# Embedding lookup, pairwise bilinear field interactions and a three-layer MLP

A Trainium2 kernel in raw Bass, and a series of changes to it. Each change is traced through the code, then its result is given.

The kernel handles 512 samples in four parts of 128. The gpsimd queue gathers embedding rows by indirect DMA into the slots of `rows`, while part 0's field pairs 12 to 15 are looked up on PE with one-hot matmuls. PE transposes the rows through the three rotating slots of the PSUM tensor `left`, DVE copies them to `xt`, and PE then multiplies them by the pair weights into `left`, where DVE takes each group and multiplies it by the other fields. The products are summed by PE selector matmuls, ACT, DVE or Pool, collected in `zsum`, copied with the dense context into `z`, and passed through three layers. `STEPS` fixes the program order on PE and DVE, and semaphores such as `rows_loaded`, `left_done`, `left_taken`, `folded` and `z_done` order the engines against each other.

## The inputs

The reference program's inputs, by name, type and shape:

~~~text
dense_ctx: float32 [512, 16]
ids: int32 [512, 32]
tbl_0: float32 [1250, 64]
tbl_1: float32 [12500, 64]
tbl_2: float32 [125000, 64]
tbl_3: float32 [12500, 64]
tbl_4: float32 [1000, 64]
tbl_5: float32 [1250, 64]
tbl_6: float32 [1000, 64]
tbl_7: float32 [1000, 64]
tbl_8: float32 [1250, 64]
tbl_9: float32 [12500, 64]
tbl_10: float32 [12500, 64]
tbl_11: float32 [1250, 64]
tbl_12: float32 [12500, 64]
tbl_13: float32 [125000, 64]
tbl_14: float32 [1000, 64]
tbl_15: float32 [125000, 64]
tbl_16: float32 [1000, 64]
tbl_17: float32 [12500, 64]
tbl_18: float32 [1000, 64]
tbl_19: float32 [12500, 64]
tbl_20: float32 [1000, 64]
tbl_21: float32 [12500, 64]
tbl_22: float32 [1250, 64]
tbl_23: float32 [1250, 64]
tbl_24: float32 [1000, 64]
tbl_25: float32 [1250, 64]
tbl_26: float32 [1000, 64]
tbl_27: float32 [1250, 64]
tbl_28: float32 [1000, 64]
tbl_29: float32 [1250, 64]
tbl_30: float32 [1000, 64]
tbl_31: float32 [1000, 64]
W_top1: float32 [512, 512]
b_top1: float32 [512]
W_top2: float32 [512, 256]
b_top2: float32 [256]
W_top3: float32 [256, 1]
L0_rec_W: float32 [496, 64, 64]
~~~

## The kernel

This version passes the check below.

~~~python
from contextlib import ExitStack
import numpy as np
import concourse.bass as bass
from concourse import mybir
ALU = mybir.AluOpType
ACT = mybir.ActivationFunctionType
AXIS = mybir.AxisListType
F32 = mybir.dt.float32
I32 = mybir.dt.int32
U32 = mybir.dt.uint32
B, F, D = 512, 32, 64
P = 128
H1, H2 = 512, 256
BT = B // P
NP = F // 2
BANK = 512
GU = 4
PARTS = BT
PB = P
HOT_FIELDS = [4, 6, 7, 14, 16, 18, 20, 24]
FIELDS = [f for f in range(F) if f not in HOT_FIELDS] + HOT_FIELDS
HOT_FROM = NP - len(HOT_FIELDS) // 2
HOT_ROWS, HOT_PER = 1024, 8
HOT_P = HOT_ROWS // HOT_PER
def units(n, *ms):
    return [(n, m) for m in ms]
GROUPS = [
    units(1, 0, None) + units(2, 0, 1),
    units(3, 0, 1, 2, None),
    units(14, 0, 1, 2, 3),
    units(15, 0, 1, 2, 3),
    units(4, 0, 1, 2, 3),
    units(5, 0, 1, 2, 3),
    units(5, 4, None) + units(6, 4, 5),
    units(6, 0, 1, 2, 3),
    units(7, 4, 5, 6, None),
    units(7, 0, 1, 2, 3),
    units(14, 4, 5, 6, 7),
    units(15, 4, 5, 6, 7),
    units(8, 0, 1, 2, 3),
    units(8, 4, 5, 6, 7),
    units(9, 0, 1, 2, 3),
    units(9, 4, 5, 6, 7),
    units(10, 0, 1, 2, 3),
    units(9, 8, None) + units(10, 8, 9),
    units(10, 4, 5, 6, 7),
    units(11, 8, 9, 10, None),
    units(11, 0, 1, 2, 3),
    units(11, 4, 5, 6, 7),
    units(14, 8, 9, 10, 11),
    units(15, 8, 9, 10, 11),
    units(12, 0, 1, 2, 3),
    units(12, 4, 5, 6, 7),
    units(12, 8, 9, 10, 11),
    units(13, 0, 1, 2, 3),
    units(13, 4, 5, 6, 7),
    units(13, 8, 9, 10, 11),
    units(13, 12, None) + units(14, 12, 13),
    units(15, 12, 13, 14, None),
]
NG = len(GROUPS)
ORDER = [
    "t1 h14 h15 h12 2A h13 t4 3A 31C 30C 24A t5 4A t0 28A t6 t3 t8 t7 t2 7C 0C t9 13D t10 12A 10C 6C 18C 5A 8C r4 "
    "s0.13 t11 27C 22A 21A 11C 16C 14C r4 23A 17C 25C 1C 29A 20C r4 26A 19C +t12-15 9A 15D +t4-7 s0.15",
    "11C 31C 8C r4 4A t0-3 2A 3A 6C 28A r1 f0 22A t8-11 7C 26A z0 15C 27C 14C r4 5A 23A 17C 20C 30C 0C r4 12A 10C "
    "24A 19C 25C 16C r4 9A 13C +t0-3 1C +t12-15 21A 18D 29A +t4-7 s1.18",
    "10C 30C r4 28A 3A 31C 25C r2 f1 z1 5A t8-11 23A 2A 27D a0.0 22A 14C 7C 19C 9A 16C r4 s2.27 13P 21A 18C a0.2 "
    "24A 15D 26A 1C 11C 20C r4 s2.15 0C 12A 17C 8C 6C r4 4A +t12-15 29A +t8-11",
    "23A t4-7 21A 19C 10P a0.1 t0-3 29A 15P 31C 1C 17C r4 26A 14P 2A 20P a0.3 4A 3A 27P 13D f2 11D s3.13 22A 5A "
    "z2 b0 16P 8C c0 9A 7P a1.2 a1.1 28A a1.3 18P 25P a1.0 0C 12A 6C 30C r4 s3.11 24A r4 e3 y3 b1 d2 c1",
    "r0 f3 z3 a2.0 a2.1 a2.2 a2.3 b2 c2",
]
def steps():
    out = []
    for part, line in enumerate(ORDER):
        for word in line.split():
            at = part + word.count("+")
            kind, rest = word.lstrip("+")[0], word.lstrip("+")[1:]
            if kind == "h":
                out.append(("hot", at, int(rest)))
            elif kind == "t":
                ends = [int(n) for n in rest.split("-")]
                out.append(("turn", at, ends[0], ends[-1] - ends[0] + 1))
            elif kind == "r":
                out.append(("reduce", int(rest)))
            elif kind == "s":
                out.append(("sum",) + tuple(int(n) for n in rest.split(".")))
            elif kind == "f":
                out.append(("fold", int(rest)))
            elif kind == "z":
                out.append(("z", int(rest)))
            elif kind in "eyd":
                out.append(({"e": "early fold", "y": "early z", "d": "early l1"}[kind], int(rest)))
            elif kind == "a":
                out.append(("l1",) + tuple(int(k) for k in rest.split(".")))
            elif kind in "bc":
                out.append((f"l{2 + (kind == 'c')}", int(rest)))
            else:
                out.append(("main", at, int(word[:-1]), word[-1]))
    return out
STEPS = steps()
WAY = {step[1:3]: step[3] for step in STEPS if step[0] == "main"}
SEQ = [step[:3] if step[0] == "main" else step for step in STEPS
       if step[0] in ("hot", "turn", "main", "l1", "l2", "l3")]
SLOT = {item: i for i, item in enumerate(SEQ)}
LEFT_BUFS = 3
LAST = PARTS - 1
LAST_SPAN = 2
def places():
    place, before = {}, {}
    free = list(range(LEFT_BUFS))
    had = [None] * LEFT_BUFS
    for step in STEPS:
        item = step[:3] if step[0] == "main" else step
        if step[0] == "early l1":
            place[step] = free.pop(0)
            before[step] = had[place[step]]
        elif step[:2] == ("l1", LAST_SPAN):
            place[item], before[item] = place["early l1", LAST_SPAN], None
        elif item in SLOT:
            s = free.pop(0)
            free.append(s)
            place[item], before[item] = s, had[s]
            had[s] = item
    return place, before
SLOT_OF, BEFORE = places()
TURN_OF = {(item[1], item[2] + i): item for item in SEQ if item[0] == "turn" for i in range(item[3])}
TURN_OF.update({item[1:]: item for item in SEQ if item[0] == "hot"})
MAINS = [item[1:] for item in SEQ if item[0] == "main"]
GOES = {way: [at for at in MAINS if WAY[at] == way] for way in "CADP"}
HALVED = [at for at in MAINS if WAY[at] in "PQ"]
DVE_SUMS = [step[1:] for step in STEPS if step[0] == "sum"]
COLS_TO = [sum(p <= part for p, _ in GOES["C"]) for part in range(PARTS)]
NACT = len(GOES["A"]) // PARTS
ACT_GROUPS = [g for part, g in GOES["A"] if part == 0]
W_ORDER = [g for part, g in MAINS if part == 0]
GATHERS = [[0, 1, 2, 3, 4, 5, 6, 7, 8, 9, 10, 11], [2, 12, 7, 13, 15, 14, 3, 6, 5, 4, 10, 1, 0, 8, 11, 9], [6, 2, 4, 3, 15,
           1, 12, 13, 0, 14, 7, 5, 10, 8, 11, 9], [10, 2, 9, 4, 0, 15, 6, 13, 12, 14, 11, 8, 5, 7, 3, 1]]
INSIDE = [g for g in range(NG) if any(m is None for _, m in GROUPS[g])]
LATEST = [g for part, g in reversed(MAINS) if part == LAST and g not in ACT_GROUPS + INSIDE][:16 - NACT]
FIRST = ACT_GROUPS + LATEST
SECOND = [g for g in range(NG) if g not in FIRST]
PLACE = {g: (c, q) for c, gs in enumerate([FIRST, SECOND]) for q, g in enumerate(gs)}
NZ = 4
def z_place(g, half, i, o):
    c, q = PLACE[g]
    return 32 * (2 * (i % 2) + half) + 2 * q + o, 2 * c + i // 2
FOLDED = [[k for k in range(NZ) if any(WAY[part, g] != "C" and PLACE[g][0] == k // 2 for g in range(NG))]
          for part in range(PARTS)]
EARLY = STEPS.index(("early fold", LAST))
assert all(step[0] != "main" or step[2] in FIRST for step in STEPS[EARLY:]) and 2 in FOLDED[LAST]
assert all(step[0] != "main" or step[1] < LAST or step[3] != "C" or step[2] in SECOND for step in STEPS[:EARLY])
STARTS = {next(at for at in GOES["C"] if at[0] == part): part for part in range(PARTS)}
LATE_COLS = [step[1:3] for step in STEPS[EARLY:] if step[0] == "main" and step[3] == "C"]
if LATE_COLS:
    STARTS[LATE_COLS[0]] = LAST + 1
COL_BUFS = 8
ACT_BUFS = 6
DVE_BUFS = 2
POOL_BUFS = 2
ROW_BUFS = 2
SPANS = [slice(0, 2 * PB), slice(2 * PB, 3 * PB), slice(3 * PB, 4 * PB)]
def moving_of(unit, half):
    n, m = unit
    if m is None:
        return n - 1 + half
    return n
def moved(n, m):
    return [n - 1, n] if m is None else [n]
def pair_index(i, j):
    return i * F - i * (i + 1) // 2 + (j - i - 1)
def runs(group):
    out = []
    for i, (n, m) in enumerate(group):
        if m is not None and out and out[-1][3] == n and out[-1][2] is not None:
            out[-1][1] += 1
        else:
            out.append([i, 1, m, n])
    return out
def build(nc, a):
    ctx = ExitStack()
    with ctx:
        def sb(name, shape, dt=F32):
            return ctx.enter_context(nc.sbuf_tensor(name, shape, dt))
        def sem(name):
            return ctx.enter_context(nc.semaphore(name))
        ident = sb("ident", [P, P])
        selector = sb("selector", [P, 62])
        ids = sb("ids", [P, BT, F], I32)
        rows = sb("rows", [P, ROW_BUFS, NP, 2, D])
        xt = sb("xt", [P, 2, NP, PB])
        w = sb("w", [P, NG, GU, P])
        prod_col = sb("prod_col", [P, COL_BUFS, 2, GU, PB])
        prod_act = sb("prod_act", [P, ACT_BUFS, 16, D])
        prod_dve = sb("prod_dve", [P, DVE_BUFS, 16, D])
        dense = sb("dense", [P, 2, B])
        sums = sb("sums", [P, 2, NZ * P])
        prod_pool = sb("prod_pool", [P, POOL_BUFS, 16, D])
        z = sb("z", [P, NZ, B])
        w1 = sb("w1", [P, NZ, H1])
        w2 = sb("w2", [P, H1 // P, H2])
        w3 = sb("w3", [P, H2 // P])
        b1 = sb("b1", [P, H1 // P])
        b2 = sb("b2", [P, H2 // P])
        h1 = sb("h1", [P, H1 // P, 2 * PB])
        h2 = sb("h2", [P, H2 // P, 2 * PB])
        y = sb("y", [1, B])
        row_no = sb("row_no", [HOT_P, HOT_PER], I32)
        row_cast = sb("row_cast", [HOT_P, HOT_PER])
        hot_ids = sb("hot_ids", [P, len(HOT_FIELDS)], I32)
        hot_cast = sb("hot_cast", [P, len(HOT_FIELDS)])
        hot = prod_col[:HOT_P].rearrange("p c h u b -> p (c h u b)").rearrange("p (f k b) -> p f k b", k=HOT_PER, b=PB)
        hot_tables = [t[:HOT_P, i, :].rearrange("p (k d) -> p k d", d=D) for t in (z, w1) for i in range(NZ)]
        left = ctx.enter_context(nc.psum_tensor("left", [P, LEFT_BUFS, 2 * BANK], F32))
        zsum = ctx.enter_context(nc.psum_tensor("zsum", [P, BANK], F32))
        acc = ctx.enter_context(nc.psum_tensor("acc", [P, BANK], F32))
        ids_loaded = sem("ids_loaded")
        hot_ids_loaded = sem("hot_ids_loaded")
        tables_loaded = [sem(f"tables_loaded{n}") for n in range(HOT_FROM, NP)]
        row_no_ready = sem("row_no_ready")
        hot_casts = sem("hot_casts")
        ids_spread = sem("ids_spread")
        hot_made = sem("hot_made")
        rows_loaded = [[sem(f"rows_loaded{s}_{n}") for n in range(NP)] for s in range(ROW_BUFS)]
        w_loaded = [sem(f"w_loaded{c}") for c in range(NG)]
        dense_zero = sem("dense_zero")
        dense_loaded = sem("dense_loaded")
        mlp_loaded = sem("mlp_loaded")
        ident_zero = sem("ident_zero")
        ident_ready = sem("ident_ready")
        selector_zero = sem("selector_zero")
        selector_ready = sem("selector_ready")
        left_done = sem("left_done")
        left_taken = sem("left_taken")
        reduce_done = sem("reduce_done")
        act_added = sem("act_added")
        act_summed = sem("act_summed")
        dve_summed = sem("dve_summed")
        pool_halved = sem("pool_halved")
        pool_summed = sem("pool_summed")
        sums_zero = sem("sums_zero")
        folded = sem("folded")
        z_done = sem("z_done")
        y_stored = sem("y_stored")
        def cols(part):
            return slice(PB * part, PB * part + PB)
        def slot(item):
            return left[:, SLOT_OF[item], :]
        def spread(i):
            return (zsum, acc)[i // 4][:HOT_P, PB * (i % 4):PB * (i % 4) + PB]
        def zsums(pair):
            return zsum[:, 2 * PB * pair:2 * PB * pair + 2 * PB]
        def block_at(k):
            return BANK * (k // 2) + PB * (k % 2)
        def sums_of(part, g):
            c, q = PLACE[g]
            a = sums[:, part % 2, 2 * P * c:2 * P * c + 2 * P]
            return a.rearrange("p (u h r) -> p h u r", u=GU, h=2)[:, :, :, 2 * q:2 * q + 2]
        def gathers(part, n):
            return sum(p % ROW_BUFS == part % ROW_BUFS for p in range(part + 1)) - (
                n >= HOT_FROM and part % ROW_BUFS == 0)
        def count(order, part):
            return sum(p <= part for p, _ in order)
        def summed(part, g):
            way = WAY[part, g]
            if way == "A":
                return act_added, GOES["A"].index((part, g)) + 1
            if way == "P":
                return pool_summed, GOES["P"].index((part, g)) + 1
            return dve_summed, DVE_SUMS.index((part, g)) + 1
        block = ctx.enter_context(nc.Block())
        @block.sync
        def _(sp):
            sp.dma_start(hot_ids[:], a["hot_ids"]).then_inc(hot_ids_loaded, 16)
            sp.dma_start(ids[:], a["ids"].rearrange("(t p) f -> p t f", p=P)).then_inc(ids_loaded, 16)
            for i, f in enumerate(HOT_FIELDS):
                sp.dma_start(hot_tables[i], a[f"tbl_{f}"].rearrange("(p k) d -> p k d", k=HOT_PER)
                             ).then_inc(tables_loaded[i // 2], 16)
            for k, g in enumerate(W_ORDER):
                if k >= 10:
                    sp.wait_ge(rows_loaded[0][GATHERS[0][min((k - 10) // 2 + 1, HOT_FROM - 1)]], 32)
                sp.dma_start(w[:, g, :, :], a["pair_w"][g]).then_inc(w_loaded[g], 16)
            sp.wait_ge(dense_zero, 1)
            for r, u in a["dense_rows"]:
                k = a["dense_rows"].index((r, u))
                sp.dma_start(dense[r:r + 1, u, :], a["dense_t"][k:k + 1, :]).then_inc(dense_loaded, 16)
            sp.wait_ge(left_taken, max(SLOT[item] for item in SEQ if item[0] == "hot") + 1)
            for dst, name in ((w1, "w_top1"), (w2, "w_top2"), (w3, "w_top3"), (b1, "b_top1"), (b2, "b_top2")):
                sp.dma_start(dst[:], a[name]).then_inc(mlp_loaded, 16)
            for i, span in enumerate(SPANS):
                sp.wait_ge(left_taken, SLOT["l3", i] + 1)
                sp.dma_start(a["out"][span, :].rearrange("b o -> o b"), y[:, span]).then_inc(y_stored, 16)
            sp.wait_ge(y_stored, 16 * len(SPANS))
        @block.gpsimd
        def _(pool):
            pool.memset(ident[:], 0.0).then_inc(ident_zero, 1)
            pool.wait_ge(ident_zero, 1)
            pool.affine_select(out=ident[:], in_=ident[:], compare_op=ALU.not_equal, fill=1.0, base=0,
                               pattern=[[-1, P]], channel_multiplier=1).then_inc(ident_ready, 1)
            pool.iota(row_no[:], pattern=[[1, HOT_PER]], base=0, channel_multiplier=HOT_PER).then_inc(row_no_ready, 1)
            pool.wait_ge(ids_loaded, 16)
            for part in range(PARTS):
                if part >= ROW_BUFS:
                    pool.wait_ge(left_taken, max(SLOT["main", part - ROW_BUFS, g] for g in range(NG)) + 1)
                for n in GATHERS[part]:
                    for h in range(2):
                        f = FIELDS[2 * n + h]
                        pool.indirect_dma_start(
                            out=rows[:, part % ROW_BUFS, n, h, :], out_offset=None,
                            in_=a[f"tbl_{f}"],
                            in_offset=bass.IndirectOffsetOnAxis(ap=ids[:, part, f:f + 1].bitcast(U32), axis=0),
                        ).then_inc(rows_loaded[part % ROW_BUFS][n], 16)
            if HALVED:
                pool.wait_ge(sums_zero, 1)
            halved = 0
            for i, (part, g) in enumerate(HALVED):
                pool.wait_ge(left_taken, SLOT["main", part, g] + 1)
                prod = prod_pool[:, i % POOL_BUFS, :, :]
                width = D // 2
                while width > (1 if WAY[part, g] == "P" else D // 8):
                    pool.tensor_tensor(prod[:, :, :width], prod[:, :, :width], prod[:, :, width:2 * width], ALU.add
                                       ).then_inc(pool_halved, 1)
                    halved += 1
                    if width > D // 4 or WAY[part, g] == "P":
                        pool.wait_ge(pool_halved, halved)
                    width //= 2
                if WAY[part, g] == "P":
                    if part >= 2:
                        pool.wait_ge(folded, part - 1)
                    last = prod.rearrange("p (h u o) d -> p h u o d", h=2, o=2)
                    pool.tensor_tensor(sums_of(part, g), last[:, :, :, :, 0], last[:, :, :, :, 1], ALU.add
                                       ).then_inc(pool_summed, 1)
        @block.scalar
        def _(act):
            act.wait_ge(sums_zero, 1)
            act.wait_ge(hot_made, len(HOT_FIELDS))
            for part in range(PARTS):
                if part:
                    act.wait_ge(act_summed, part)
                for j, g in enumerate(g for p, g in GOES["A"] if p == part):
                    act.wait_ge(left_taken, SLOT["main", part, g] + 1)
                    for e in range(16):
                        half, i, o = e // 8, e // 2 % 4, e % 2
                        k = 64 * i + 32 * half + 2 * PLACE[g][1] + o
                        p = prod_act[:, (NACT * part + j) % ACT_BUFS, e, :]
                        op = act.activation(p, p, ACT.Copy, accum_out=acc[:, k:k + 1])
                    op.then_inc(act_added, 1)
                if part >= 2:
                    act.wait_ge(folded, part - 1)
                act.wait_ge(act_added, NACT * (part + 1))
                act.activation(sums[:, part % 2, :2 * P].rearrange("p (k r) -> p k r", r=32)[:, :, :2 * NACT],
                               acc[:, :2 * P].rearrange("p (k r) -> p k r", r=32)[:, :, :2 * NACT],
                               ACT.Copy).then_inc(act_summed, 1)
        @block.vector
        def _(dve):
            dve.memset(selector[:], 0.0).then_inc(selector_zero, 1)
            dve.wait_ge(selector_zero, 1)
            dve.memset(selector[0:D, 30:31], 1.0)
            dve.memset(selector[D:P, 31:32], 1.0).then_inc(selector_ready, 1)
            dve.memset(dense[:], 0.0).then_inc(dense_zero, 1)
            dve.memset(sums[:], 0.0).then_inc(sums_zero, 1)
            dve.wait_ge(row_no_ready, 1)
            dve.tensor_copy(row_cast[:], row_no[:]).then_inc(hot_casts, 1)
            dve.wait_ge(hot_ids_loaded, 16)
            dve.tensor_copy(hot_cast[:], hot_ids[:]).then_inc(hot_casts, 1)
            for i in range(len(HOT_FIELDS)):
                if i == 0:
                    dve.wait_ge(hot_casts, 2)
                if i % 4 == 0:
                    dve.wait_ge(ids_spread, min(i + 4, len(HOT_FIELDS)))
                dve.tensor_tensor(hot[:, i, :, :], spread(i).unsqueeze(1).to_broadcast([HOT_P, HOT_PER, PB]),
                                  row_cast[:].unsqueeze(2).to_broadcast([HOT_P, HOT_PER, PB]), ALU.is_equal
                                  ).then_inc(hot_made, 1)
            def take_hot(item):
                _, part, n = item
                dve.tensor_copy(xt[:, part, n, :], slot(item)[:, :PB]).then_inc(left_taken, 1)
            def take_turned(item):
                _, part, n, count = item
                dve.tensor_copy(xt[:, part % 2, n:n + count, :].rearrange("p n b -> p (n b)"), slot(item)[:, :PB * count]
                                ).then_inc(left_taken, 1)
            def take_row_group(item):
                _, part, g = item
                n, m = GROUPS[g][0]
                way = WAY[part, g]
                ring, bufs, order = {"A": (prod_act, ACT_BUFS, GOES["A"]), "D": (prod_dve, DVE_BUFS, GOES["D"]),
                                     "P": (prod_pool, POOL_BUFS, HALVED), "Q": (prod_pool, POOL_BUFS, HALVED)}[way]
                i = order.index((part, g))
                if i >= bufs:
                    dve.wait_ge(*summed(*order[i - bufs]))
                out = ring[:, i % bufs, :, :]
                for k in range(m, m + GU):
                    if SLOT[TURN_OF[part, k]] > SLOT[item]:
                        dve.wait_ge(rows_loaded[part % ROW_BUFS][k], 32 * gathers(part, k))
                other = rows[:, part % ROW_BUFS, m:m + GU, :, :].rearrange("p m h d -> p (m h d)")
                dve.tensor_tensor(out.rearrange("p (h j) d -> p h (j d)", h=2),
                                  slot(item).rearrange("p (h j) -> p h j", h=2),
                                  other.unsqueeze(1).to_broadcast([P, 2, BANK]), ALU.mult).then_inc(left_taken, 1)
            def take_col_group(item):
                _, part, g = item
                c = GOES["C"].index((part, g))
                if c >= COL_BUFS:
                    dve.wait_ge(reduce_done, c - COL_BUFS + 1)
                turned = max(SLOT[TURN_OF[part, k]] for n, m in GROUPS[g] for k in moved(n, m))
                others = max([SLOT[TURN_OF[part, m]] for n, m in GROUPS[g] if m is not None])
                if others > turned:
                    dve.wait_ge(left_taken, others + 1)
                out = prod_col[:, c % COL_BUFS, :, :, :]
                inp = slot(item).rearrange("p (h u b) -> p h u b", h=2, b=PB)
                for i, count, m, n in runs(GROUPS[g]):
                    if m is None:
                        op = dve.tensor_tensor(out[:, :, i, :], inp[:, :, i, :], xt[:, part % 2, n - 1:n + 1, :],
                                               ALU.mult)
                    else:
                        other = xt[:, part % 2, m:m + count, :].unsqueeze(1).to_broadcast([P, 2, count, PB])
                        op = dve.tensor_tensor(out[:, :, i:i + count, :], inp[:, :, i:i + count, :], other, ALU.mult)
                op.then_inc(left_taken, 1)
            def take_l1(item):
                _, i, k = item
                n = SPANS[i].stop - SPANS[i].start
                at = block_at(k) if i == LAST_SPAN else 0
                dve.tensor_scalar(h1[:, k, :n], slot(item)[:, at:at + n], b1[:, k:k + 1], 0.0, ALU.add, ALU.max
                                  ).then_inc(left_taken, 1)
            def take_l2(item):
                _, i = item
                n = SPANS[i].stop - SPANS[i].start
                for k in range(H2 // P):
                    op = dve.tensor_scalar(h2[:, k, :n], slot(item)[:, BANK * k:BANK * k + n], b2[:, k:k + 1], 0.0,
                                           ALU.add, ALU.max)
                op.then_inc(left_taken, 1)
            def take_l3(item):
                _, i = item
                n = SPANS[i].stop - SPANS[i].start
                dve.tensor_copy(y[:, SPANS[i]], slot(item)[0:1, :n]).then_inc(left_taken, 1)
            def sum_rows(part, g):
                if DVE_SUMS[0] == (part, g):
                    dve.wait_ge(sums_zero, 1)
                if part >= 2:
                    dve.wait_ge(folded, part - 1)
                if WAY[part, g] == "D":
                    dve.wait_ge(left_taken, SLOT["main", part, g] + 1)
                    prod = prod_dve[:, GOES["D"].index((part, g)) % DVE_BUFS, :, :]
                else:
                    i = HALVED.index((part, g))
                    dve.wait_ge(pool_halved, sum(2 if WAY[at] == "Q" else 5 for at in HALVED[:i + 1]))
                    prod = prod_pool[:, i % POOL_BUFS, :, :D // 4]
                dve.tensor_reduce(sums_of(part, g), prod.rearrange("p (h u o) d -> p h u o d", h=2, o=2), AXIS.X, ALU.add
                                  ).then_inc(dve_summed, 1)
            def take_z(part):
                if part == 0:
                    dve.wait_ge(dense_loaded, 16 * NP)
                dve.wait_ge(folded, part + 1 + (part == LAST))
                op = dve.tensor_copy(z[:, :2, cols(part)], zsums(0).rearrange("p (c b) -> p c b", b=PB))
                if part < LAST:
                    op = take_z_inside(part)
                op.then_inc(z_done, 1)
            def take_z_inside(part):
                return dve.tensor_tensor(z[:, 2:, cols(part)], zsums(1).rearrange("p (c b) -> p c b", b=PB),
                                         dense[:, :, cols(part)], ALU.add)
            for step in STEPS:
                kind = step[0]
                if kind in ("reduce", "fold", "early fold", "early l1"):
                    continue
                if kind == "early z":
                    dve.wait_ge(folded, LAST + 1)
                    take_z_inside(LAST).then_inc(z_done, 1)
                    continue
                if kind == "sum":
                    sum_rows(*step[1:])
                    continue
                if kind == "z":
                    take_z(step[1])
                    continue
                item = step[:3] if kind == "main" else step
                if item == ("l1", 0, 0):
                    dve.wait_ge(mlp_loaded, 80)
                both = item[:2] == ("l1", LAST_SPAN) and item[2] % 2 == 0
                dve.wait_ge(left_done, SLOT[item] + 1 + both)
                if kind == "hot":
                    take_hot(item)
                elif kind == "turn":
                    take_turned(item)
                elif kind == "l1":
                    take_l1(item)
                elif kind == "l2":
                    take_l2(item)
                elif kind == "l3":
                    take_l3(item)
                elif step[3] == "C":
                    take_col_group(item)
                else:
                    take_row_group(item)
        @block.tensor
        def _(pe):
            def spread_ids():
                pe.wait_ge(ident_ready, 1)
                pe.wait_ge(hot_casts, 2)
                for i in range(len(HOT_FIELDS)):
                    pe.matmul(spread(i), hot_cast[:, i:i + 1].to_broadcast([P, HOT_P]), ident[:], start=True, stop=True
                              ).then_inc(ids_spread, 1)
            def look_up(item):
                _, part, n = item
                i = 2 * (n - HOT_FROM)
                pe.wait_ge(tables_loaded[n - HOT_FROM], 32)
                pe.wait_ge(hot_made, i + 2)
                for k in range(HOT_PER):
                    for h in range(2):
                        mm = pe.matmul(slot(item)[D * h:D * h + D, :PB], hot_tables[i + h][:, k, :], hot[:, i + h, k, :],
                                       start=(k == 0), stop=(k == HOT_PER - 1), tile_position=(0, D * h))
                mm.then_inc(left_done, 1)
            def turn(item):
                _, part, n, count = item
                for i in range(count):
                    pe.wait_ge(rows_loaded[part % ROW_BUFS][n + i], 32 * gathers(part, n + i))
                    mm = pe.transpose(slot(item)[:, PB * i:PB * i + PB],
                                      rows[:, part % ROW_BUFS, n + i, :, :].rearrange("p h d -> p (h d)"), ident[:])
                mm.then_inc(left_done, 1)
            def row_group(item):
                _, part, g = item
                n = GROUPS[g][0][0]
                for half in range(2):
                    own = slice(D * half, D * half + D)
                    mm = pe.matmul(slot(item)[:, BANK * half:BANK * half + BANK], xt[own, part % 2, n, :],
                                   w[own, g, :, :], start=True, stop=True)
                mm.then_inc(left_done, 1)
            def col_group(item):
                _, part, g = item
                for i, unit in enumerate(GROUPS[g]):
                    for half in range(2):
                        own = slice(D * half, D * half + D)
                        col = BANK * half + PB * i
                        mm = pe.matmul(slot(item)[:, col:col + PB], w[own, g, i, :],
                                       xt[own, part % 2, moving_of(unit, half), :], start=True, stop=True)
                mm.then_inc(left_done, 1)
            def reduce(c):
                part, g = GOES["C"][c]
                pair, q = PLACE[g]
                pe.wait_ge(left_taken, SLOT["main", part, g] + 1)
                first = (part, g) in STARTS
                if STARTS.get((part, g)):
                    pe.wait_ge(z_done, STARTS[part, g])
                for half in range(2):
                    for odd in range(2):
                        s = 2 * odd + half
                        mm = pe.matmul(zsums(pair)[32 * s:32 * s + 32, :],
                                       selector[:, 30 - 2 * q:62 - 2 * q],
                                       prod_col[:, c % COL_BUFS, half, odd::2, :],
                                       start=first, stop=False, tile_position=(0, 32 * s))
                mm.then_inc(reduce_done, 1)
            def fold(part):
                pe.wait_ge(act_summed, part + 1)
                if count(DVE_SUMS, part):
                    pe.wait_ge(dve_summed, count(DVE_SUMS, part))
                if count(GOES["P"], part):
                    pe.wait_ge(pool_summed, count(GOES["P"], part))
                if part == LAST:
                    pe.wait_ge(z_done, LAST + 1)
                fold_chunks(part, [k for k in FOLDED[part] if part < LAST or k < 2], part == LAST and not LATE_COLS)
            def early_fold():
                pe.wait_ge(dve_summed, sum(step[0] == "sum" for step in STEPS[:EARLY]))
                pooled = sum(step[0] == "main" and step[3] == "P" for step in STEPS[:EARLY])
                if pooled:
                    pe.wait_ge(pool_summed, pooled)
                fold_chunks(LAST, [k for k in FOLDED[LAST] if k >= 2], False)
            def fold_chunks(part, chunks, start):
                for k in chunks:
                    mm = pe.matmul(zsums(k // 2)[:, PB * (k % 2):PB * (k % 2) + PB],
                                   sums[:, part % 2, P * k:P * k + P], ident[:],
                                   start=start and k == 0, stop=(k == chunks[-1]))
                mm.then_inc(folded, 1)
            def early_layer1():
                pe.wait_ge(mlp_loaded, 80)
                pe.wait_ge(z_done, LAST + 1)
                for k in range(H1 // P):
                    for c in (2, 3):
                        pe.matmul(slot(("early l1", LAST_SPAN))[:, block_at(k):block_at(k) + PB], w1[:, c, P * k:P * k + P],
                                  z[:, c, SPANS[LAST_SPAN]], start=(k % 2 == 0 and c == 2),
                                  stop=False)
            def layer1(item):
                _, i, k = item
                n = SPANS[i].stop - SPANS[i].start
                if i == LAST_SPAN:
                    pe.wait_ge(z_done, PARTS + 1)
                    for c in (0, 1):
                        mm = pe.matmul(slot(item)[:, block_at(k):block_at(k) + PB], w1[:, c, P * k:P * k + P], z[:, c, SPANS[i]],
                                       start=False, stop=(k % 2 == 1 and c == 1))
                else:
                    pe.wait_ge(mlp_loaded, 80)
                    pe.wait_ge(z_done, SPANS[i].stop // PB)
                    for c in range(NZ):
                        mm = pe.matmul(slot(item)[:, :n], w1[:, c, P * k:P * k + P], z[:, c, SPANS[i]],
                                       start=(c == 0), stop=(c == NZ - 1))
                mm.then_inc(left_done, 1)
            def layer2(item):
                _, i = item
                n = SPANS[i].stop - SPANS[i].start
                for k in range(H1 // P):
                    pe.wait_ge(left_taken, SLOT["l1", i, k] + 1)
                    for o in range(H2 // P):
                        mm = pe.matmul(slot(item)[:, BANK * o:BANK * o + n], w2[:, k, P * o:P * o + P], h1[:, k, :n],
                                       start=(k == 0), stop=(k == H1 // P - 1))
                mm.then_inc(left_done, 1)
            def layer3(item):
                _, i = item
                n = SPANS[i].stop - SPANS[i].start
                pe.wait_ge(left_taken, SLOT["l2", i] + 1)
                for k in range(H2 // P):
                    mm = pe.matmul(slot(item)[0:1, :n], w3[:, k:k + 1], h2[:, k, :n],
                                   start=(k == 0), stop=(k == H2 // P - 1))
                mm.then_inc(left_done, 1)
            spread_ids()
            reduced = 0
            for step in STEPS:
                kind = step[0]
                if kind in ("sum", "z", "early z"):
                    continue
                if kind == "early fold":
                    early_fold()
                    continue
                if kind == "reduce":
                    for _ in range(step[1]):
                        reduce(reduced)
                        reduced += 1
                    continue
                if kind == "fold":
                    fold(step[1])
                    continue
                item = step[:3] if kind == "main" else step
                if BEFORE[item]:
                    pe.wait_ge(left_taken, SLOT[BEFORE[item]] + 1)
                if kind == "early l1":
                    early_layer1()
                    continue
                if kind == "hot":
                    look_up(item)
                elif kind == "turn":
                    turn(item)
                elif kind == "l1":
                    layer1(item)
                elif kind == "l2":
                    layer2(item)
                elif kind == "l3":
                    layer3(item)
                else:
                    _, part, g, way = step
                    pe.wait_ge(left_taken, max(SLOT[TURN_OF[part, k]] for n, m in GROUPS[g] for k in moved(n, m)) + 1)
                    if part == 0:
                        pe.wait_ge(w_loaded[g], 16)
                    if (part, g) == GOES["C"][0]:
                        pe.wait_ge(selector_ready, 1)
                    if way == "C":
                        col_group(item)
                    else:
                        row_group(item)
def kernel(**inputs):
    import concourse.bacc as bacc
    from concourse.bass_utils import run_bass_kernel_spmd
    w = np.asarray(inputs["L0_rec_W"])
    none = np.zeros((D, D), w.dtype)
    w_top1 = np.asarray(inputs["W_top1"])
    pair_w = np.zeros((NG, P, GU, P), w.dtype)
    row_of = np.zeros((P, NZ), np.int64)
    dense_at = {}
    for g, group in enumerate(GROUPS):
        for i, (n, m) in enumerate(group):
            for half in range(2):
                if m is None:
                    k = n - 1 + half
                    own, others = FIELDS[2 * k + half], [None, None]
                    others[1 - half] = FIELDS[2 * k + 1 - half]
                    place = [len(w) + k] * 2
                else:
                    own, others = FIELDS[2 * n + half], FIELDS[2 * m:2 * m + 2]
                    place = [None, None]
                both = [none, none]
                for o, other in enumerate(others):
                    if other is not None:
                        place[o] = pair_index(min(own, other), max(own, other))
                        both[o] = w[place[o]] if own < other else w[place[o]].T
                pair_w[g, D * half:D * half + D, i] = np.concatenate(both, axis=1)
                for o in range(2):
                    r, c = z_place(g, half, i, o)
                    row_of[r, c] = place[o]
                    if place[o] >= len(w):
                        dense_at[place[o] - len(w)] = (r, c - 2)
    arrays = {f"tbl_{f}": np.asarray(inputs[f"tbl_{f}"]) for f in range(F)}
    for f in HOT_FIELDS:
        tbl = np.zeros((HOT_ROWS, D), arrays[f"tbl_{f}"].dtype)
        tbl[:len(arrays[f"tbl_{f}"])] = arrays[f"tbl_{f}"]
        arrays[f"tbl_{f}"] = tbl
    arrays["ids"] = np.asarray(inputs["ids"])
    arrays["hot_ids"] = arrays["ids"][:PB, HOT_FIELDS]
    arrays["pair_w"] = pair_w
    arrays["dense_t"] = np.asarray(inputs["dense_ctx"]).T
    arrays["w_top1"] = w_top1[row_of]
    arrays["w_top2"] = np.asarray(inputs["W_top2"]).reshape(H1 // P, P, H2).transpose(1, 0, 2)
    arrays["w_top3"] = np.asarray(inputs["W_top3"]).reshape(H2 // P, P).T
    arrays["b_top1"] = np.asarray(inputs["b_top1"]).reshape(H1 // P, P).T
    arrays["b_top2"] = np.asarray(inputs["b_top2"]).reshape(H2 // P, P).T
    arrays = {k: np.ascontiguousarray(v) for k, v in arrays.items()}
    nc = bacc.Bacc("TRN2", target_bir_lowering=False, num_devices=1)
    aps = {k: nc.dram_tensor(f"{k}_dram", v.shape, mybir.dt.from_np(v.dtype), kind="ExternalInput").ap()
           for k, v in arrays.items()}
    aps["out"] = nc.dram_tensor("out_dram", (B, 1), F32, kind="ExternalOutput").ap()
    aps["dense_rows"] = [dense_at[k] for k in range(NP)]
    build(nc, aps)
    arrays = {f"{k}_dram": v for k, v in arrays.items()}
    return run_bass_kernel_spmd(nc, [arrays], core_ids=[0]).results[0]["out_dram"]
~~~

## The check

Each version is built for the chip and then run in the instruction-level simulator with its race detector on. The run must end, and the outputs must be finite and agree with the reference within bounds. A version can fail by a data race (a PSUM bank conflict among them), a semaphore race, a deadlock, NaN or inf, wrong values, a read of memory that it has not written, or a refusal by the build. The simulator fills memory that was never written with NaN and refuses most reads of bytes that still belong to an earlier tile.

## Change 1, to the kernel above

~~~diff
--- before.py
+++ after.py
@@ -60,15 +60,16 @@
 ]
 NG = len(GROUPS)
 ORDER = [
-    "t1 h14 h15 h12 2A h13 t4 3A 31C 30C 24A t5 4A t0 28A t6 t3 t8 t7 t2 7C 0C t9 13D t10 12A 10C 6C 18C 5A 8C r4 "
-    "s0.13 t11 27C 22A 21A 11C 16C 14C r4 23A 17C 25C 1C 29A 20C r4 26A 19C +t12-15 9A 15D +t4-7 s0.15",
-    "11C 31C 8C r4 4A t0-3 2A 3A 6C 28A r1 f0 22A t8-11 7C 26A z0 15C 27C 14C r4 5A 23A 17C 20C 30C 0C r4 12A 10C "
-    "24A 19C 25C 16C r4 9A 13C +t0-3 1C +t12-15 21A 18D 29A +t4-7 s1.18",
-    "10C 30C r4 28A 3A 31C 25C r2 f1 z1 5A t8-11 23A 2A 27D a0.0 22A 14C 7C 19C 9A 16C r4 s2.27 13P 21A 18C a0.2 "
-    "24A 15D 26A 1C 11C 20C r4 s2.15 0C 12A 17C 8C 6C r4 4A +t12-15 29A +t8-11",
-    "23A t4-7 21A 19C 10P a0.1 t0-3 29A 15P 31C 1C 17C r4 26A 14P 2A 20P a0.3 4A 3A 27P 13D f2 11D s3.13 22A 5A "
-    "z2 b0 16P 8C c0 9A 7P a1.2 a1.1 28A a1.3 18P 25P a1.0 0C 12A 6C 30C r4 s3.11 24A r4 e3 y3 b1 d2 c1",
-    "r0 f3 z3 a2.0 a2.1 a2.2 a2.3 b2 c2",
+    "h12 h13 h14 h15 27A t0-3 31C 24C 2A 30C r2 1C 0C r1 t8-11 3A 29C 17C 22A r2 12A 14C 16C 19C 20A r1 t4-7 r1 25A "
+    "23C 5A 9A r2 28D 6C 18A 7C r2 21C 13A 26A 11C 15A r2 s0.28 r1 8C 4C +t7-12 r1 10C",
+    "r1 t13-15 26A 19C 22A 29C r2 30C 15A f0 t4-6 18A 25A z0 17C 31C 8C r4 11C 28C 10D 2A r2 t0-3 27A 20A 9A 6C r2 "
+    "3A 23C 14C 7C 21C r2 4C 5A s1.10 1C 12A r4 16C 24C +t8-15 0C 13A",
+    "r1 30C 29C 23C r2 26A 17C 15A 28D r1 f1 22A z1 13A 10D 25A s2.10 r1 s2.28 r1 a0.3 a0.2 12A 3A 2A 31C a0.0 t0-7 "
+    "24D 19C 4C 27A r2 8C 21P 16C 0C r2 18A 5A 6C 1C a0.1 +t8-15 7D s2.24 20A 9A s2.7 b0 11P +12A +19C +23D r2 +2A "
+    "+20A +17C r1 +16D +31C +3A +22A r2 14P",
+    "15A t0-7 c0 29P 9A 30C 24P 1C r1 f2 z2 11P 5A 13A r2 25A 7P 8C 6C 4P r3 18A 21P 26A 0C 14P r2 s3.23 a1.2 a1.0 "
+    "a1.1 s3.16 r1 28D 27A 10D",
+    "a1.3 e3 y3 s3.28 s3.10 b1 d2 f3 z3 c1 a2.0 a2.1 a2.2 a2.3 b2 c2",
 ]
 def steps():
     out = []
@@ -134,8 +135,12 @@
 NACT = len(GOES["A"]) // PARTS
 ACT_GROUPS = [g for part, g in GOES["A"] if part == 0]
 W_ORDER = [g for part, g in MAINS if part == 0]
-GATHERS = [[0, 1, 2, 3, 4, 5, 6, 7, 8, 9, 10, 11], [2, 12, 7, 13, 15, 14, 3, 6, 5, 4, 10, 1, 0, 8, 11, 9], [6, 2, 4, 3, 15,
-           1, 12, 13, 0, 14, 7, 5, 10, 8, 11, 9], [10, 2, 9, 4, 0, 15, 6, 13, 12, 14, 11, 8, 5, 7, 3, 1]]
+GATHERS = [
+    [0, 1, 2, 3, 8, 9, 10, 11, 4, 5, 6, 7],
+    [7, 8, 9, 10, 11, 12, 13, 14, 15, 4, 5, 6, 0, 1, 2, 3],
+    [8, 9, 10, 11, 12, 13, 14, 15, 4, 5, 6, 7, 0, 1, 2, 3],
+    [8, 9, 10, 11, 12, 13, 14, 15, 0, 1, 2, 3, 4, 5, 6, 7],
+]
 INSIDE = [g for g in range(NG) if any(m is None for _, m in GROUPS[g])]
 LATEST = [g for part, g in reversed(MAINS) if part == LAST and g not in ACT_GROUPS + INSIDE][:16 - NACT]
 FIRST = ACT_GROUPS + LATEST
@@ -256,6 +261,9 @@
             c, q = PLACE[g]
             a = sums[:, part % 2, 2 * P * c:2 * P * c + 2 * P]
             return a.rearrange("p (u h r) -> p h u r", u=GU, h=2)[:, :, :, 2 * q:2 * q + 2]
+        def paced(part, j):
+            ahead = [at for at in MAINS if at[0] == part - 1]
+            return ahead[3 * j // 2]
         def gathers(part, n):
             return sum(p % ROW_BUFS == part % ROW_BUFS for p in range(part + 1)) - (
                 n >= HOT_FROM and part % ROW_BUFS == 0)
@@ -302,7 +310,9 @@
             for part in range(PARTS):
                 if part >= ROW_BUFS:
                     pool.wait_ge(left_taken, max(SLOT["main", part - ROW_BUFS, g] for g in range(NG)) + 1)
-                for n in GATHERS[part]:
+                for j, n in enumerate(GATHERS[part]):
+                    if part:
+                        pool.wait_ge(left_taken, SLOT[("main",) + paced(part, j)] + 1)
                     for h in range(2):
                         f = FIELDS[2 * n + h]
                         pool.indirect_dma_start(
@@ -436,13 +446,8 @@
                     dve.wait_ge(sums_zero, 1)
                 if part >= 2:
                     dve.wait_ge(folded, part - 1)
-                if WAY[part, g] == "D":
-                    dve.wait_ge(left_taken, SLOT["main", part, g] + 1)
-                    prod = prod_dve[:, GOES["D"].index((part, g)) % DVE_BUFS, :, :]
-                else:
-                    i = HALVED.index((part, g))
-                    dve.wait_ge(pool_halved, sum(2 if WAY[at] == "Q" else 5 for at in HALVED[:i + 1]))
-                    prod = prod_pool[:, i % POOL_BUFS, :, :D // 4]
+                dve.wait_ge(left_taken, SLOT["main", part, g] + 1)
+                prod = prod_dve[:, GOES["D"].index((part, g)) % DVE_BUFS, :, :]
                 dve.tensor_reduce(sums_of(part, g), prod.rearrange("p (h u o) d -> p h u o d", h=2, o=2), AXIS.X, ALU.add
                                   ).then_inc(dve_summed, 1)
             def take_z(part):
@@ -511,8 +516,11 @@
                 _, part, n, count = item
                 for i in range(count):
                     pe.wait_ge(rows_loaded[part % ROW_BUFS][n + i], 32 * gathers(part, n + i))
-                    mm = pe.transpose(slot(item)[:, PB * i:PB * i + PB],
-                                      rows[:, part % ROW_BUFS, n + i, :, :].rearrange("p h d -> p (h d)"), ident[:])
+                    for half in range(2):
+                        own = slice(D * half, D * half + D)
+                        mm = pe.transpose(slot(item)[:, BANK * half + D * i:BANK * half + D * i + D],
+                                          rows[own, part % ROW_BUFS, n + i, :, :].rearrange("p h d -> p (h d)"),
+                                          ident[own, own])
                 mm.then_inc(left_done, 1)
             def row_group(item):
                 _, part, g = item
~~~

The change rewrites ORDER and GATHERS, paces gathers on left_taken, limits sum_rows to prod_dve, and makes turn transpose each 64-partition half into its own bank. Two things are to be checked: whether every paced wait can be met before PE or DVE needs the rows it delays, and whether the slot(item) columns that take_turned copies are those turn writes, in the order xt needs.

`paced` returns `ahead[3 * j // 2]`, so with j at most 15 the index reaches 22 of the previous part's 32 mains. In the new `ORDER` the first turns of parts 1, 2 and 3 follow 31, 30 and 27 mains of the part before. No named group needs a gather held behind its own wait, and this place closes. Every `s` word names a D group, so the shortened `sum_rows` reads the right buffer.

In `turn`, half 0 writes columns `D * i` onward and half 1 writes `BANK + D * i` onward. For part 0's `t0-3` that is 0–255 and 512–767. `take_turned` copies `slot(item)[:, :PB * count]`, columns 0–511.

The items before it, `h12 h13 h14 h15 27A`, use slots 0, 1, 2, 0, 1, so `t0-3` gets slot 2. There `h14` wrote only columns 0–127. Columns 256–511 of that slot were never written when DVE reads them. The written columns also interleave the pairs in the wrong order for `xt`, which would corrupt values on a chip too, but this first read stops the run before any value is compared.

Verdict: it reads memory that it has not written, or goes out of bounds.

Result: the version read memory that it had not written, or went out of bounds.

~~~text
RuntimeError: Attempt to read data for psum tensor left (id: 1) accessed memory that's partially uninitialized
~~~

## Change 2, to the kernel above

~~~diff
--- before.py
+++ after.py
@@ -134,8 +134,12 @@
 NACT = len(GOES["A"]) // PARTS
 ACT_GROUPS = [g for part, g in GOES["A"] if part == 0]
 W_ORDER = [g for part, g in MAINS if part == 0]
-GATHERS = [[0, 1, 2, 3, 4, 5, 6, 7, 8, 9, 10, 11], [2, 12, 7, 13, 15, 14, 3, 6, 5, 4, 10, 1, 0, 8, 11, 9], [6, 2, 4, 3, 15,
-           1, 12, 13, 0, 14, 7, 5, 10, 8, 11, 9], [10, 2, 9, 4, 0, 15, 6, 13, 12, 14, 11, 8, 5, 7, 3, 1]]
+GATHERS = [
+    [0, 1, 2, 3, 8, 9, 10, 11, 4, 5, 6, 7],
+    [7, 8, 9, 10, 11, 12, 13, 14, 15, 4, 5, 6, 0, 1, 2, 3],
+    [8, 9, 10, 11, 12, 13, 14, 15, 4, 5, 6, 7, 0, 1, 2, 3],
+    [8, 9, 10, 11, 12, 13, 14, 15, 0, 1, 2, 3, 4, 5, 6, 7],
+]
 INSIDE = [g for g in range(NG) if any(m is None for _, m in GROUPS[g])]
 LATEST = [g for part, g in reversed(MAINS) if part == LAST and g not in ACT_GROUPS + INSIDE][:16 - NACT]
 FIRST = ACT_GROUPS + LATEST
@@ -256,6 +260,9 @@
             c, q = PLACE[g]
             a = sums[:, part % 2, 2 * P * c:2 * P * c + 2 * P]
             return a.rearrange("p (u h r) -> p h u r", u=GU, h=2)[:, :, :, 2 * q:2 * q + 2]
+        def paced(part, j):
+            ahead = [at for at in MAINS if at[0] == part - 1]
+            return ahead[3 * j // 2]
         def gathers(part, n):
             return sum(p % ROW_BUFS == part % ROW_BUFS for p in range(part + 1)) - (
                 n >= HOT_FROM and part % ROW_BUFS == 0)
@@ -302,7 +309,9 @@
             for part in range(PARTS):
                 if part >= ROW_BUFS:
                     pool.wait_ge(left_taken, max(SLOT["main", part - ROW_BUFS, g] for g in range(NG)) + 1)
-                for n in GATHERS[part]:
+                for j, n in enumerate(GATHERS[part]):
+                    if part:
+                        pool.wait_ge(left_taken, SLOT[("main",) + paced(part, j)] + 1)
                     for h in range(2):
                         f = FIELDS[2 * n + h]
                         pool.indirect_dma_start(
~~~

The change reorders GATHERS and makes each gather after part 0 wait on left_taken for a main group of the previous part, chosen by paced. Two things are to be checked: whether every group that paced names is taken without needing a gather queued behind that wait, and whether GATHERS still lists each part's field pairs exactly once, as the rows_loaded counts from gathers require.

`paced` returns `ahead[3 * j // 2]`, whose index ends at 22: `23A` of part 0, `24A` of part 1, `1C` of part 2. The first turn of part 1, `+t12-15`, follows 30 part-0 mains. Part 2's `+t0-3` follows 28 of part 1, and part 3's `+t12-15` follows 31 of part 2. Up to a named group PE and DVE therefore read only earlier parts' rows, gathered earlier in the gpsimd program.

Pool's additions stand after all gathers, yet the one P group up to `1C` is `13P`, `HALVED[0]`, which DVE writes without waiting for Pool. The reuse waits name `15D` of part 0 and `29A` of part 1, and the turns before those read parts 1 and 2, already issued. Every wait can be met.

`GATHERS[0]` lists pairs 0–11 once, and the other lists hold 0–15 once each. Each entry adds 2 × 16 = 32. `gathers` gives 1 for part 0's pairs 0–11 and for part 1, 2 for part 3, and for part 2 gives 2 below pair 12 and 1 from there. The waits of 32 and 64 match.

Verdict: it passes the check.

Result: the version passed the check.

## Change 3, on top of change 2

~~~diff
--- before.py
+++ after.py
@@ -60,15 +60,16 @@
 ]
 NG = len(GROUPS)
 ORDER = [
-    "t1 h14 h15 h12 2A h13 t4 3A 31C 30C 24A t5 4A t0 28A t6 t3 t8 t7 t2 7C 0C t9 13D t10 12A 10C 6C 18C 5A 8C r4 "
-    "s0.13 t11 27C 22A 21A 11C 16C 14C r4 23A 17C 25C 1C 29A 20C r4 26A 19C +t12-15 9A 15D +t4-7 s0.15",
-    "11C 31C 8C r4 4A t0-3 2A 3A 6C 28A r1 f0 22A t8-11 7C 26A z0 15C 27C 14C r4 5A 23A 17C 20C 30C 0C r4 12A 10C "
-    "24A 19C 25C 16C r4 9A 13C +t0-3 1C +t12-15 21A 18D 29A +t4-7 s1.18",
-    "10C 30C r4 28A 3A 31C 25C r2 f1 z1 5A t8-11 23A 2A 27D a0.0 22A 14C 7C 19C 9A 16C r4 s2.27 13P 21A 18C a0.2 "
-    "24A 15D 26A 1C 11C 20C r4 s2.15 0C 12A 17C 8C 6C r4 4A +t12-15 29A +t8-11",
-    "23A t4-7 21A 19C 10P a0.1 t0-3 29A 15P 31C 1C 17C r4 26A 14P 2A 20P a0.3 4A 3A 27P 13D f2 11D s3.13 22A 5A "
-    "z2 b0 16P 8C c0 9A 7P a1.2 a1.1 28A a1.3 18P 25P a1.0 0C 12A 6C 30C r4 s3.11 24A r4 e3 y3 b1 d2 c1",
-    "r0 f3 z3 a2.0 a2.1 a2.2 a2.3 b2 c2",
+    "h12 h13 h14 h15 27A t0-3 31C 24C 2A 30C r2 1C 0C r1 t8-11 3A 29C 17C 22A r2 12A 14C 16C 19C 20A r1 t4-7 r1 25A "
+    "23C 5A 9A r2 28D 6C 18A 7C r2 21C 13A 26A 11C 15A r2 s0.28 r1 8C 4C +t7-12 r1 10C",
+    "r1 t13-15 26A 19C 22A 29C r2 30C 15A f0 t4-6 18A 25A z0 17C 31C 8C r4 11C 28C 10D 2A r2 t0-3 27A 20A 9A 6C r2 "
+    "3A 23C 14C 7C 21C r2 4C 5A s1.10 1C 12A r4 16C 24C +t8-15 0C 13A",
+    "r1 30C 29C 23C r2 26A 17C 15A 28D r1 f1 22A z1 13A 10D 25A s2.10 r1 s2.28 r1 a0.3 a0.2 12A 3A 2A 31C a0.0 t0-7 "
+    "24D 19C 4C 27A r2 8C 21P 16C 0C r2 18A 5A 6C 1C a0.1 +t8-15 7D s2.24 20A 9A s2.7 b0 11P +12A +19C +23D r2 +2A "
+    "+20A +17C r1 +16D +31C +3A +22A r2 14P",
+    "15A t0-7 c0 29P 9A 30C 24P 1C r1 f2 z2 11P 5A 13A r2 25A 7P 8C 6C 4P r3 18A 21P 26A 0C 14P r2 s3.23 a1.2 a1.0 "
+    "a1.1 s3.16 r1 28D 27A 10D",
+    "a1.3 e3 y3 s3.28 s3.10 b1 d2 f3 z3 c1 a2.0 a2.1 a2.2 a2.3 b2 c2",
 ]
 def steps():
     out = []
@@ -162,7 +163,7 @@
 ACT_BUFS = 6
 DVE_BUFS = 2
 POOL_BUFS = 2
-ROW_BUFS = 2
+ROW_BUFS = 3
 SPANS = [slice(0, 2 * PB), slice(2 * PB, 3 * PB), slice(3 * PB, 4 * PB)]
 def moving_of(unit, half):
     n, m = unit
~~~

The change replaces ORDER with a new schedule, including turns of six and eight field pairs, and raises ROW_BUFS from 2 to 3. Two things are to be checked: whether the SBUF tensors fit in a partition with three rows slots, and whether the new reduce counts finish each part's column groups before its fold and start the next part's only once z_done can be reached.

A slot of `rows` is 16 × 2 × 64 × 4 = 8,192 bytes, so three take 24,576 per partition. `w` takes 65,536, `prod_col` 32,768, `prod_act` 24,576 and `xt` 16,384. The remaining tensors declared before `h1` take 46,360, which brings the sum to 210,200.

The Trainium skill's "SBUF — State Buffer" puts the usable part of a partition at ≈208 KiB, 212,992 bytes. Only about 2,792 remain, while `h1` is 4 × 256 × 4 = 4,096 bytes. `nc.sbuf_tensor` cannot place `h1`, and `build` ends before any engine program is written.

In the new `ORDER` the four parts hold 18, 18, 12 and 8 column groups. The `r` words add up to 18 before `f0`, 18 from there to `f1`, 12 to `f2` and 8 to `e3`. `z0`, `z1` and `z2` each stand after their fold and before the next part's first reduce, so the waits for `z_done` at 1, 2 and 3 can be met. That place holds, and the shortage at `h1` decides.

Verdict: the build refuses it.

Result: the version was refused by the build.

~~~text
AssertionError: ran out of SBUF while allocating tensor h1 (dt.float32[128, 4, 256]); need 4096B, have 2584B (base=226760, top=229344)
  line 715, in kernel: build(nc, aps)
  line 210, in build: h1 = sb("h1", [P, H1 // P, 2 * PB])
  line 189, in sb: return ctx.enter_context(nc.sbuf_tensor(name, shape, dt))
~~~
